# A change to a kernel

A Trainium2 kernel in raw Bass. Each change is traced through the code before it is run; then its result is given, and at the end why.

## The inputs

From the reference program:

~~~python
kernel_name = 'mk_conv_preact_d1_conv_nchw256_3b7cc1'
_drawn_inputs = setup_inputs
def setup_inputs(seed: int = 0):
    np.random.seed(seed)
    _w = jnp.asarray
    def _rec_inputs():
        import jax
        import jax.numpy as jnp
        _gk = jax.random.key(seed)
        x = -0.0003957 + 1 * jax.random.normal(jax.random.fold_in(_gk, 1), (16, 256, 56, 56), jnp.float32)
        return x
    x = _rec_inputs()
    def _L0_conv_setup():
        import jax, jax.numpy as jnp
        import numpy as np
        from jax import lax
        EPS = 0.0001
        K, STRIDE, PAD = (3, 1, 1)
        def _conv_nchw(x, w, stride, pad):
            return lax.conv_general_dilated(x, w, window_strides=(stride, stride), padding=[(pad, pad), (pad, pad)], dimension_numbers=('NCHW', 'OIHW', 'NCHW'))
        key = jax.random.key(seed)
        ks = jax.random.split(key, 6)
        N, C, H, W = (16, 256, 56, 56)
        Cout = 256
        return {'x': jax.random.normal(ks[0], (N, C, H, W), jnp.float32), 'bn_gamma': jax.random.uniform(ks[1], (C,), jnp.float32, 0.5, 1.5), 'bn_beta': jax.random.normal(ks[2], (C,), jnp.float32) * 0.1, 'conv_w': jax.random.normal(ks[3], (Cout, C, K, K), jnp.float32) * (1.0 / np.sqrt(C * K * K)), 'conv_b': jax.random.normal(ks[4], (Cout,), jnp.float32) * 0.01, 'beta_conv_b': jax.random.normal(ks[5], (1,), jnp.float32) * 0.01}
    _L0_conv_all = _L0_conv_setup()
    _L0_conv_in = {k: v for k, v in _L0_conv_all.items() if k in ('bn_gamma', 'bn_beta', 'conv_w', 'conv_b', 'beta_conv_b', )}
    del _L0_conv_all
    return {
        "x": x,
        "L0_conv_bn_gamma": _L0_conv_in["bn_gamma"],
        "L0_conv_bn_beta": _L0_conv_in["bn_beta"],
        "L0_conv_conv_w": _L0_conv_in["conv_w"],
        "L0_conv_conv_b": _L0_conv_in["conv_b"],
        "L0_conv_beta_conv_b": _L0_conv_in["beta_conv_b"],
    }
def setup_inputs(seed=0):
    import zlib
    import numpy as np
    out = dict(_drawn_inputs(seed))
    spreads = {}
    factors = {'L0_conv_conv_b': 8.0}
    for name, (base, spread) in spreads.items():
        noise = np.random.default_rng([zlib.crc32(name.encode()), seed]).standard_normal(out[name].shape)
        drawn = base * np.exp(spread * noise) if base else spread * noise
        out[name] = jnp.asarray(drawn.astype(out[name].dtype))
    for name, factor in factors.items():
        out[name] = (out[name] * factor).astype(out[name].dtype)
    return out
~~~

## The kernel

This version passes the check below. Parts that the changes do not touch are left out, as marked.

~~~python
from contextlib import ExitStack
import concourse.bass as bass
from concourse import mybir
F32 = mybir.dt.float32
F16 = mybir.dt.float16
U32 = mybir.dt.uint32
ALU = mybir.AluOpType
ACT = mybir.ActivationFunctionType
AX = mybir.AxisListType
P = 128
NI, C, H, W = 16, 256, 56, 56
CT = C // P
HR = H // 2
HPX = HR * W
XR = HR + 1
UR = HR + 3
Q = HR // 4
N = Q * W
K6 = 6
G4 = 2 * CT
GROUP = 8
GN_EPS, BN_EPS = 1e-5, 1e-4
VPLANE = {0: 0, 5: 1, 1: 2, 2: 3, 3: 4, 4: 5}
FIRST, SECOND, THIRD = (1, 3), (2, 4), (0, 5)
C_GROUP, C_COUNT = 0, P
C_FOLD = C_COUNT + W
C_WIDTH = C_FOLD + 32
SQ = 32
NB = HPX // SQ
TERMS = tuple((ci, digits, dx) for ci in range(CT) for dx in (1, 0, 2) for digits in range(2))
PIECES = 7
PIECE = H * W // PIECES
LAST_PARTS = ((0, N // 2), (N // 2, N))
def conv_preact(nc, x, w_t, gamma, beta, conv_b, beta_b, consts, sum_rows, map_rows, out):
    x_v = x.rearrange("n (c p) (h r) w -> n c h p (r w)", p=P, h=2)
    out_v = out.rearrange("n (c p) (h r) w -> n c h p (r w)", p=P, h=2)
    x_rows = x.rearrange("n (c p) h w -> n c p (h w)", p=P)
    row_windows = bass.AP(sum_rows.tensor, 0, [[(H + 2) * W, NI], [W, H], [1, 3 * W]])
    w_v = w_t.rearrange("(c p) t o -> p c (t o)", p=P)
    with ExitStack() as ctx:
        def sb(name, shape, dt=F32):
            return ctx.enter_context(nc.sbuf_tensor(name, shape, dt))
        def sem(name):
            return ctx.enter_context(nc.semaphore(name))
        xb = sb("xb", [P, CT, 2, XR * W])
        y = sb("y", [P, G4, HPX])
        U = sb("U", [P, CT, 2, K6, 3, C], F16)
        V = sb("V", [P, 2, CT, K6, 2, N], F16)
        u = sb("u", [P, 2, UR, W], F16)
        T = sb("T", [P, 66, W], F16)
        T8 = sb("T8", [P, HR, W], F16)
        D = sb("D", [P, 2, HR, W], F16)
        r = sb("r", [P, CT, HPX])
        ssum = sb("ssum", [P, HPX])
        quarter = sb("quarter", [P, 2, NB])
        bmap = sb("bmap", [P, 2, HPX])
        sn = sb("sn", [P, 2, 2, 2, N])
        ds = sb("ds", [P, 2, N])
        cs49 = sb("cs49", [NB, 2, SQ])
        crow = sb("crow", [H, 3, W + 2])
        vsum = sb("vsum", [H, W + 2])
        hsum = sb("hsum", [H, 2, W])
        bm = sb("bm", [H, W])
        rcount = sb("rcount", [H, W])
        cst = sb("cst", [P, C_WIDTH])
# ... lines 66 to 74 left out
        AB = sb("AB", [P, NI, 2, CT])
        eps = sb("eps", [P, 2])
        ab = sb("ab", [P, 2, 2, CT])
        spare = ssum[:, :]
        tmp = spare[:, 0:8 * NI * CT].rearrange("p (k s) -> p k s", k=8)
        bnv = spare[:, 8 * NI * CT:8 * (NI + 1) * CT].rearrange("p (k c) -> p k c", k=8)
        scratch = V[:, :, :, :, :, :].rearrange("p a c k h n -> p (a c k h n)").bitcast(F32)
# ... lines 82 to 85 left out
        acc = ctx.enter_context(nc.psum_tensor("acc", [P, 2, 2, 512], F32))
        csum = ctx.enter_context(nc.psum_tensor("csum", [P, 512], F32))
        box = ctx.enter_context(nc.psum_tensor("box", [P, 512], F32))
        w_in = [sem(f"w_in{c}") for c in range(CT)]
        vec_in, cst_in = sem("vec_in"), sem("cst_in")
        x_in = [sem(f"x_in{g}") for g in range(G4)]
# ... lines 92 to 98 left out
        step, dev_ready, grp = sem("step"), sem("dev_ready"), sem("grp")
        var_ready, root_out, coef_ready = (
            sem(s) for s in ("var_ready", "root_out", "coef_ready"))
        pads = sem("pads")
        ab_ready, u_ready, t_ready, t4_ready, t8_ready, cq_done, aq_done, v_ready = (
            sem(s) for s in ("ab_ready", "u_ready", "t_ready", "t4_ready", "t8_ready", "cq_done", "aq_done",
                             "v_ready"))
        quarter_ready = sem("quarter_ready")
        abs_done, q_ready, s_ready, cs_done, cs8_ready, cs_stored, crow_in = (
            sem(s) for s in ("abs_done", "q_ready", "s_ready", "cs_done", "cs8_ready",
                             "cs_stored", "crow_in"))
# ... lines 110 to 113 left out
        first_done, second_done, third_done, snap1, snap2 = (
            sem(s) for s in ("first_done", "second_done", "third_done", "snap1", "snap2"))
        ds_done, mid_done, y03_done, scaled, last_added = (
            sem(s) for s in ("ds_done", "mid_done", "y03_done", "scaled", "last_added"))
        WA = 13
        WP = 15
        def arrived(n):
            return 16 * n + 16
        def at_least(eng, s, value):
            if not (isinstance(value, int) and value <= 0):
                eng.wait_ge(s, value)
        def stat_image(k):
            pair, at = divmod(k, 4)
            return NI - 2 - 2 * pair + (at < 2), int(at < 2), at % 2
        def stat_buffer(a, c):
            if a:
                return y[:, 2 * c:2 * c + 2].rearrange("p g f -> p (g f)")
            return xb[:, c].rearrange("p h f -> p (h f)")[:, 0:H * W]
        def own_rows(g):
            first = W * (g // 2)
            return xb[:, g % 2, g // 2, first:first + HPX]
        def quads(t):
            return t.rearrange("p (q i w) -> p q i w", i=4, w=W)
        def by_row(t):
            return t.rearrange("p (q w) -> p q w", w=W)
        block = ctx.enter_context(nc.Block())
        @block.sync
        def _(sp):
# ... lines 142 to 146 left out
            def load_rows(src, g):
                h = g // 2
                first = (HR - 1) * W * h
                sp.dma_start(xb[:, g % 2, h], src[g % 2, :, first:first + XR * W]).then_inc(x_in[g], 16)
# ... lines 151 to 156 left out
            for c in range(CT):
                sp.wait_ge(stats_read, 2 * NI - 5 + c)
                for g in (c, 2 + c):
                    load_rows(x_rows[0], g)
            def crow_load(m):
                sp.wait_ge(cs8_ready, m + 1)
                sp.dma_start(sum_rows[m, W:W + H * W].rearrange("(h k f) -> k h f", h=2, f=SQ), cs49[:, :, :])\
                  .then_inc(cs_stored, 16)
                sp.wait_ge(cs_stored, 16 * m + 16)
                at_least(sp, vsum_ready, m)
                sp.dma_start(crow[:, :, 1:W + 1], row_windows[m].rearrange("r (k w) -> r k w", w=W))\
                  .then_inc(crow_in, 16)
            def load(n, src, g):
                if g == 3:
                    sp.wait_ge(u_ready, 4 * n + 8)
                if g < 3 or isinstance(n, int) and n == 0:
                    sp.wait_ge(abs_done, 4 * n + g + 5)
                load_rows(src, g)
            def first_load(g):
                sp.wait_ge(u_ready, g + 1)
                sp.wait_ge(abs_done, g + 1)
                load_rows(x_rows[1], g)
            def map_load(n, h):
                if h:
                    at_least(sp, scaled, 4 * n)
                sp.dma_start(bmap[:, h, :],
                             map_rows[n:n + 1, h * HPX:(h + 1) * HPX].to_broadcast([P, HPX]))\
                  .then_inc(bmap_in[h], 16)
            def map_store(n):
                sp.wait_ge(bm_ready, n + 1)
                sp.dma_start(map_rows[n].rearrange("(r w) -> r w", w=W), bm[:, :]).then_inc(bm_stored, 16)
                sp.wait_ge(bm_stored, 16 * n + 16)
            def image(n, ahead=None):
                crow_load(n)
                if ahead is not None:
                    load(n, ahead, 0)
                map_store(n)
                map_load(n, 0)
                if ahead is not None:
                    load(n, ahead, 1)
                map_load(n, 1)
                if ahead is not None:
                    load(n, ahead, 2)
                if ahead is not None:
                    load(n, ahead, 3)
            for g in range(G4):
                first_load(g)
            sp.wait_ge(zeros_in, 16)
            crow_load(0)
            map_store(0)
            map_load(0, 0)
            map_load(0, 1)
            for g in range(G4):
                load(0, x_rows[2], g)
            for n in range(1, NI - 2):
                image(n, x_rows[n + 2])
            image(NI - 2)
            image(NI - 1)
            for k, (lo, hi) in enumerate(LAST_PARTS):
                sp.wait_ge(last_added, k + 1)
                sp.dma_start(out_v[NI - 1, 1, 1][:, 4 * lo:4 * hi], y[:, 3, 4 * lo:4 * hi]).then_inc(last_out[k], 16)
            for g in range(G4):
                sp.wait_ge(y_out[g], 16 * (NI - (g == 3)))
            for k in range(2):
                sp.wait_ge(last_out[k], 16)
# ... lines 222 to 224 left out
            def after_own():
                pool.wait_ge(w_pool, done[0])
            def signal(ins):
                ins.then_inc(w_pool, 1)
                done[0] += 1
# ... lines 230 to 251 left out
            def store(s):
                n, g = divmod(s, G4)
                pool.wait_ge(x_added[g], 16 * n + 16)
                pool.dma_start(out_v[n, g % 2, g // 2], y[:, g]).then_inc(y_out[g], 16)
# ... lines 256 to 263 left out
        def _(act):
# ... lines 265 to 299 left out
            def coefficients(m, a):
                src = AB[:, m:m + 1] if isinstance(m, int) else AB[:, bass.ds(m, 1)]
                nc.scalar.activation(ab[:, a:a + 1], src, ACT.Copy).then_inc(ab_ready, 1)
                act.wait_ge(ab_ready, m + 1)
            def sign(m, a, g):
                s, c = 4 * m + g, g % 2
                act.wait_ge(x_in[g], arrived(m))
                at_least(act, t_ready, s - 1)
                nc.scalar.activation(u[:, g % 2, 1:1 + XR], by_row(xb[:, c, g // 2]),
                                     ACT.Sign, scale=ab[:, a, 0, c:c + 1], bias=ab[:, a, 1, c:c + 1])\
                  .then_inc(u_ready, 1)
            def planes(m, g):
                s, h = 4 * m + g, g // 2
                act.wait_ge(cq_done, s)
                act.wait_ge(aq_done, s)
                act.wait_ge(u_ready, s + 1)
                nc.scalar.activation(T[:, 30:60], u[:, g % 2, h:h + HR + 2], ACT.Relu, scale=2.0).then_inc(t_ready, 1)
                act.wait_ge(t_ready, s + 1)
                nc.scalar.activation(T8[:, :], T[:, 30:30 + HR], ACT.Copy, scale=4.0, bias=-3.0).then_inc(t8_ready, 1)
            def absolute(m, a, g):
                c, h = g % 2, g // 2
                act.wait_ge(x_in[g], arrived(m))
                if g < 3:
                    act.wait_ge(u_ready, 4 * m + g + 1)
                at_least(act, s_ready, 2 * m + h)
                nc.scalar.activation(r[:, c, 0:HPX], own_rows(g), ACT.Abs, scale=ab[:, a, 0, c:c + 1],
                                     bias=ab[:, a, 1, c:c + 1]).then_inc(abs_done, 1)
            def complement(m, h):
                act.wait_ge(abs_done, 4 * m + 2 * h + 2)
                nc.scalar.activation(r[:, 1, 0:HPX], r[:, 1, 0:HPX], ACT.Relu, scale=-1.0, bias=1.0)\
                  .then_inc(q_ready, 1)
            def channel_sums(m):
                act.wait_ge(cs_done, 2 * m + 2)
                at_least(act, cs_stored, 16 * m)
                nc.scalar.activation(cs49[:, :, :].rearrange("p h f -> p (h f)"), csum[0:NB, 0:2 * SQ],
                                     ACT.Copy, bias=float(P)).then_inc(cs8_ready, 1)
            def snapshot(n, g, half):
                s, b = 4 * n + g, g % 2
                act.wait_ge((first_done, second_done)[half], s + 1)
                at_least(act, mid_done, s - 1)
                nc.scalar.activation(sn[:, b, half], acc[:, b, :, 0:N], ACT.Copy, scale=inv_s[:, b:b + 1])\
                  .then_inc((snap1, snap2)[half], 1)
            act.wait_ge(coef_ready, 1)
            act.wait_ge(pads, 5)
            act.wait_ge(scale_ready, 2)
            coefficients(0, 0)
            sign(0, 0, 0)
            sign(0, 0, 1)
            sign(0, 0, 2)
            absolute(0, 0, 0)
# ... lines 350 to 352 left out
            snapshot(0, 0, 0)
            absolute(0, 0, 2)
            absolute(0, 0, 3)
            snapshot(0, 1, 0)
            snapshot(0, 0, 1)
            complement(0, 1)
            coefficients(1, 1)
            sign(1, 1, 0)
            planes(1, 0)
            sign(1, 1, 1)
            snapshot(0, 1, 1)
            channel_sums(0)
            planes(1, 1)
            snapshot(0, 2, 0)
            absolute(1, 1, 0)
            absolute(1, 1, 1)
            complement(1, 0)
            sign(1, 1, 2)
            snapshot(0, 2, 1)
            planes(1, 2)
            snapshot(0, 3, 0)
            sign(1, 1, 3)
            absolute(1, 1, 2)
            absolute(1, 1, 3)
            complement(1, 1)
            def image(n, a):
                for g in range(G4):
                    snapshot(n - 1, 3, 1) if g == 0 else snapshot(n, g - 1, 1)
                    planes(n, 3) if g == 0 else planes(n + 1, g - 1)
                    if g == 0:
                        channel_sums(n)
                        coefficients(n + 1, 1 - a)
                    snapshot(n, g, 0)
                    sign(n + 1, 1 - a, g)
                    for k in ((0,), (1,), (2, 3), ())[g]:
                        absolute(n + 1, 1 - a, k)
                        if k % 2:
                            complement(n + 1, k // 2)
            with act.Fori(0, (NI - 2) // 2) as i:
                image(2 * i + 1, 1)
                image(2 * i + 2, 0)
            for g in range(G4):
                snapshot(NI - 2, 3, 1) if g == 0 else snapshot(NI - 1, g - 1, 1)
                if g == 0:
                    planes(NI - 1, 3)
                    channel_sums(NI - 1)
                snapshot(NI - 1, g, 0)
            snapshot(NI - 1, 3, 1)
        @block.tensor
        def _(pe):
            pe.wait_ge(pads, 2)
            for c in range(CT):
                pe.wait_ge(w_abs, c + 1)
# ... lines 406 to 419 left out
            nc.tensor.matmul(acc[:, 0, 0, 0:NI * CT], grouped, mv[:, :, :, 1].rearrange("p n c -> p (n c)"),
                             start=True, stop=False).then_inc(grp, 1)
            pe.wait_ge(dev_ready, 1)
            nc.tensor.matmul(acc[:, 0, 0, 0:NI * CT], grouped, tmp[:, 1, :], start=False, stop=True)\
              .then_inc(grp, 1)
            def quarter_sums(m, h):
                pe.wait_ge(quarter_ready, 2 * m + h + 1)
                if h == 0:
                    at_least(pe, cs8_ready, m)
                nc.tensor.matmul(csum[0:NB, h * SQ:(h + 1) * SQ], quarter[:, h, :], cst[:, C_FOLD:C_FOLD + SQ],
                                 start=True, stop=True).then_inc(cs_done, 1)
            def products(n, a, g, planes, done, by_channels=False):
                h, co = g // 2, g % 2
                for part in range(CT if by_channels else 1):
                    if by_channels:
                        pe.wait_ge(v_ready, part + 1)
                    for bank, k in enumerate(planes):
                        for i, (ci, digits, dx) in enumerate(TERMS):
                            if by_channels and ci != part:
                                continue
                            lo, hi = max(0, 1 - dx), W - max(0, dx - 1)
                            last = nc.tensor.matmul(
                                by_row(acc[:, g % 2, bank, 0:N])[:, :, lo:hi],
                                U[:, ci, digits, k, dx, co * P:(co + 1) * P],
                                by_row(V[:, a, ci, VPLANE[k], h])[:, :, lo + dx - 1:hi + dx - 1],
                                start=(planes is FIRST and i == 0),
                                stop=(planes is THIRD and i == len(TERMS) - 1), skip_group_check=True)
                last.then_inc(done, 1)
            def first(n, a, g, by_channels=False):
                at_least(pe, y03_done, 4 * n + g - 1)
                products(n, a, g, FIRST, first_done, by_channels)
            def second(n, a, g):
                pe.wait_ge(snap1, 4 * n + g + 1)
                products(n, a, g, SECOND, second_done)
            def third(n, a, g):
                pe.wait_ge(snap2, 4 * n + g + 1)
                products(n, a, g, THIRD, third_done)
            def image(n, a):
                for g in range(G4):
                    if g % 2 == 0:
                        pe.wait_ge(v_ready, 4 * n + 2 + g)
                    first(n, a, g)
                    if g == 0:
                        quarter_sums(n, 0)
                        quarter_sums(n, 1)
                    third(n - 1, 1 - a, 3) if g == 0 else third(n, a, g - 1)
                    second(n, a, g)
            pe.wait_ge(coef_ready, 1)
            pe.wait_ge(root_out, 1)
            pe.wait_ge(var_ready, 1)
            pe.wait_ge(w_pool, WP * CT)
            first(0, 0, 0, by_channels=True)
            first(0, 0, 1)
            second(0, 0, 0)
            third(0, 0, 0)
            second(0, 0, 1)
            quarter_sums(0, 0)
            quarter_sums(0, 1)
            pe.wait_ge(v_ready, 4)
            first(0, 0, 2)
            third(0, 0, 1)
            second(0, 0, 2)
            first(0, 0, 3)
            third(0, 0, 2)
            second(0, 0, 3)
            with pe.Fori(0, (NI - 2) // 2) as i:
                image(2 * i + 1, 1)
                image(2 * i + 2, 0)
            image(NI - 1, 1)
            third(NI - 1, 1, 3)
        @block.vector
        def _(dve):
            steps = [0]
            def chain(ins):
                steps[0] += 1
                ins.then_inc(step, 1)
                dve.wait_ge(step, steps[0])
# ... lines 497 to 590 left out
            nc.vector.tensor_tensor(off, off, vec[:, 1, :], ALU.add)
            chain(nc.vector.tensor_tensor(of_ab(1), of_ab(0), by_c(mg), ALU.mult))
            nc.vector.tensor_tensor(of_ab(1), all_n(off), of_ab(1), ALU.subtract).then_inc(coef_ready, 1)
            def transform(m, a, g):
                c, h, s = g % 2, g // 2, 4 * m + g
                pair = lambda at: T[:, at:at + 62].rearrange("p (j r) w -> p j r w", j=2)[:, :, 0:28:4]
                rows = lambda t, at: t.rearrange("p (q i) w -> p i q w", i=4)[:, at:at + 2]
                both = lambda at: D[:, :, at:HR:4]
                vk = lambda first, step: V[:, a, c, first:first + step + 1:step, h].rearrange(
                    "p k (q w) -> p k q w", w=W)
                at_least(dve, v_ready, s)
                at_least(dve, cq_done, s)
                if isinstance(m, int) and m == 0:
                    dve.wait_ge(u_ready, s + 1)
                    nc.vector.tensor_scalar(T[:, 30:60], u[:, g % 2, h:h + HR + 2], 0.0, 2.0, ALU.max, ALU.mult)\
                      .then_inc(t_ready, 1)
                dve.wait_ge(t_ready, s + 1)
                nc.vector.tensor_scalar(T[:, 1:28:2], T[:, 31:58:2], 2.0, None, ALU.mult).then_inc(t4_ready, 1)
                if isinstance(m, int) and m == 0:
                    nc.vector.tensor_scalar(T8[:, :], T[:, 30:30 + HR], 4.0, 3.0, ALU.mult, ALU.subtract)\
                      .then_inc(t8_ready, 1)
                dve.wait_ge(t4_ready, s + 1)
                nc.vector.tensor_tensor(rows(D[:, 1], 1), pair(3), pair(1), ALU.subtract).then_inc(aq_done, 1)
                dve.wait_ge(t8_ready, s + 1)
                nc.vector.tensor_tensor(D[:, 0], T[:, 32:32 + HR], T8[:, :], ALU.subtract).then_inc(cq_done, 1)
                if not (isinstance(m, int) and m <= 1):
                    dve.wait_ge(third_done, 4 * m - 6 + 2 * h)
                dve.wait_ge(cq_done, s + 1)
                nc.vector.tensor_tensor(vk(0, 1), rows(D[:, 0], 2), rows(D[:, 0], 0), ALU.subtract)
                dve.wait_ge(aq_done, s + 1)
                nc.vector.tensor_tensor(vk(2, 2), both(2), both(1), ALU.add)
                nc.vector.tensor_tensor(vk(3, 2), both(2), both(1), ALU.subtract).then_inc(v_ready, 1)
            def pair_sum(m, h):
                dve.wait_ge(abs_done, 4 * m + 2 * h + 1)
                dve.wait_ge(q_ready, 2 * m + h + 1)
                at_least(dve, quarter_ready, 2 * m + h)
                nc.vector.scalar_tensor_tensor(out=ssum[:, :], in0=r[:, 0, 0:HPX], scalar=1.0, in1=r[:, 1, 0:HPX],
                                               op0=ALU.min, op1=ALU.subtract).then_inc(s_ready, 1)
            def fold(m, h):
                dve.wait_ge(s_ready, 2 * m + h + 1)
                at_least(dve, cs_done, 2 * m)
                nc.vector.tensor_reduce(quarter[:, h, :], ssum[:, :].rearrange("p (b i) -> p b i", i=SQ), AX.X,
                                        ALU.add, apply_transpose=True).then_inc(quarter_ready, 1)
            def beta_map(n):
                dve.wait_ge(crow_in, 16 * n + 16)
                nc.vector.tensor_reduce(vsum[:, :], crow[:, :, :].rearrange("r k w -> r w k"), AX.X, ALU.add)\
                  .then_inc(vsum_ready, 1)
                dve.wait_ge(vsum_ready, n + 1)
                nc.vector.tensor_tensor(hsum[:, 0, :], vsum[:, 0:W], vsum[:, 1:W + 1], ALU.add).then_inc(hpart, 1)
                dve.wait_ge(hpart, n + 1)
                nc.vector.tensor_tensor(hsum[:, 1, :], hsum[:, 0, :], vsum[:, 2:W + 2], ALU.add)\
                  .then_inc(hsum_ready, 1)
                dve.wait_ge(hsum_ready, n + 1)
                at_least(dve, bm_stored, 16 * n)
                nc.vector.scalar_tensor_tensor(out=bm[:, :], in0=hsum[:, 1, :], scalar=bb[0:H, :], in1=rcount[:, :],
                                               op0=ALU.add, op1=ALU.mult).then_inc(bm_ready, 1)
            def mid(n, g):
                s, b = 4 * n + g, g % 2
                dve.wait_ge(snap2, s + 1)
                at_least(dve, y03_done, s)
                nc.vector.scalar_tensor_tensor(out=ds[:, :, :], in0=sn[:, b, 0], scalar=2.0, in1=sn[:, b, 1],
                                               op0=ALU.mult, op1=ALU.subtract).then_inc(ds_done, 1)
                at_least(dve, y_out[g], 16 * n)
                dve.wait_ge(ds_done, s + 1)
                yq = quads(y[:, g])
                nc.vector.scalar_tensor_tensor(out=yq[:, :, 1], in0=by_row(sn[:, b, 1, 1]), scalar=2.0,
                                               in1=by_row(ds[:, 0]), op0=ALU.mult, op1=ALU.add)
                nc.vector.scalar_tensor_tensor(out=yq[:, :, 2], in0=by_row(ds[:, 1]), scalar=4.0,
                                               in1=by_row(sn[:, b, 1, 0]), op0=ALU.mult, op1=ALU.add)\
                  .then_inc(mid_done, 1)
            def ends(n, g):
                s, b = 4 * n + g, g % 2
                dve.wait_ge(third_done, s + 1)
                for k, scale in ((0, inv_s), (1, inv_8)):
                    ins = nc.vector.scalar_tensor_tensor(
                        out=quads(y[:, g])[:, :, 3 * k], in0=by_row(acc[:, b, k, 0:N]), scalar=scale[:, b:b + 1],
                        in1=by_row(ds[:, 1 - k]), op0=ALU.mult, op1=ALU.add)
                ins.then_inc(y03_done, 1)
            def finish(n, g, part=None):
                s, b, h = 4 * n + g, g % 2, g // 2
                lo, hi = (4 * at for at in part or (0, N))
                dve.wait_ge(mid_done, s + 1)
                dve.wait_ge(y03_done, s + 1)
                dve.wait_ge(bmap_in[h], 16 * n + 16)
                nc.vector.scalar_tensor_tensor(out=y[:, g, lo:hi], in0=y[:, g, lo:hi], scalar=vec[:, 2, b:b + 1],
                                               in1=bmap[:, h, lo:hi], op0=ALU.add, op1=ALU.mult).then_inc(scaled, 1)
# ... lines 677 to 680 left out
                  .then_inc(last_added, 1)
            dve.wait_ge(w_pool, WP * CT)
            dve.wait_ge(coef_ready, 1)
            transform(0, 0, 0)
            transform(0, 0, 1)
            transform(0, 0, 2)
            pair_sum(0, 0)
            fold(0, 0)
            transform(0, 0, 3)
            pair_sum(0, 1)
            mid(0, 0)
            ends(0, 0)
            fold(0, 1)
            mid(0, 1)
            transform(1, 1, 0)
            beta_map(0)
            ends(0, 1)
            pair_sum(1, 0)
            transform(1, 1, 1)
            mid(0, 2)
            fold(1, 0)
            transform(1, 1, 2)
            ends(0, 2)
            pair_sum(1, 1)
            fold(1, 1)
            finish(0, 0)
            def image(n, a, prep=True):
                before = lambda g, back: (n, g - back) if g >= back else (n - 1, 4 + g - back)
                for g in range(G4):
                    if prep:
                        finish(*before(g, 3))
                    else:
                        for late in ((3,), (3, 2), (2,), (2,))[g]:
                            finish(*before(g, late))
                    if prep and g == 3:
                        pair_sum(n + 1, 1)
                    if prep and g == 2:
                        fold(n + 1, 0)
                    if g == 0:
                        transform(n, a, 3)
                    elif prep:
                        transform(n + 1, 1 - a, g - 1)
                    mid(*before(g, 1))
                    ends(*before(g, 1))
                    if g == 0:
                        beta_map(n)
                    if prep and g == 1:
                        pair_sum(n + 1, 0)
                    if prep and g == 3:
                        fold(n + 1, 1)
            with dve.Fori(0, (NI - 2) // 2) as i:
                image(2 * i + 1, 1)
                image(2 * i + 2, 0)
            image(NI - 1, 1, prep=False)
            finish(NI - 1, 2)
            mid(NI - 1, 3)
            ends(NI - 1, 3)
            for k in range(2):
                finish(NI - 1, 3, LAST_PARTS[k])
                add_last(k)
def kernel(x, L0_conv_bn_gamma, L0_conv_bn_beta, L0_conv_conv_w, L0_conv_conv_b, L0_conv_beta_conv_b):
# ... lines 742 to 744 left out
    def column(v):
        return np.ascontiguousarray(np.asarray(v).reshape(CT, P).T)
# ... lines 747 to 751 left out
    rows = np.arange(H)
# ... lines 753 to 765 left out
    args = {name: nc.dram_tensor(name, v.shape, F32, kind="ExternalInput").ap() for name, v in arrays.items()}
    sum_rows = nc.dram_tensor("sum_rows", (NI, (H + 2) * W), F32, kind="Internal").ap()
    map_rows = nc.dram_tensor("map_rows", (NI, H * W), F32, kind="Internal").ap()
    out = nc.dram_tensor("out", (NI, C, H, W), F32, kind="ExternalOutput").ap()
# ... lines 770 to 774 left out
~~~

## The check

Each version is built for the chip and then run in the instruction-level simulator with its race detector on. The run must end, and the outputs must be finite and agree with the reference within bounds. A version can fail by a data race, a semaphore race, a deadlock, NaN or inf, wrong values, a read of memory that it has not written, or a refusal by the build. The simulator fills memory that was never written with NaN and refuses most reads of bytes that still belong to an earlier tile.

## Change 1, to the kernel above

~~~diff
--- before.py
+++ after.py
@@ -56,7 +56,7 @@
         bmap = sb("bmap", [P, 2, HPX])
         sn = sb("sn", [P, 2, 2, 2, N])
         ds = sb("ds", [P, 2, N])
-        cs49 = sb("cs49", [NB, 2, SQ])
+        cs98 = sb("cs98", [2 * NB, SQ])
         crow = sb("crow", [H, 3, W + 2])
         vsum = sb("vsum", [H, W + 2])
         hsum = sb("hsum", [H, 2, W])
@@ -75,6 +75,8 @@
         AB = sb("AB", [P, NI, 2, CT])
         eps = sb("eps", [P, 2])
         ab = sb("ab", [P, 2, 2, CT])
+        neg_b = sb("neg_b", [P, 1])
+        D00 = sn[:, 1].rearrange("p k b n -> p (k b n)").bitcast(F16).rearrange("p (j r w) -> p j r w", j=2, w=W)
         spare = ssum[:, :]
         tmp = spare[:, 0:8 * NI * CT].rearrange("p (k s) -> p k s", k=8)
         bnv = spare[:, 8 * NI * CT:8 * (NI + 1) * CT].rearrange("p (k c) -> p k c", k=8)
@@ -100,9 +102,10 @@
         var_ready, root_out, coef_ready = (
             sem(s) for s in ("var_ready", "root_out", "coef_ready"))
         pads = sem("pads")
-        ab_ready, u_ready, t_ready, t4_ready, t8_ready, cq_done, aq_done, v_ready = (
-            sem(s) for s in ("ab_ready", "u_ready", "t_ready", "t4_ready", "t8_ready", "cq_done", "aq_done",
+        ab_ready, u0_ready, u_ready, t_ready, t4_ready, t8_ready, cq_done, aq_done, v_ready = (
+            sem(s) for s in ("ab_ready", "u0_ready", "u_ready", "t_ready", "t4_ready", "t8_ready", "cq_done", "aq_done",
                              "v_ready"))
+        v_first = sem("v_first")
         quarter_ready = sem("quarter_ready")
         abs_done, q_ready, s_ready, cs_done, cs8_ready, cs_stored, crow_in = (
             sem(s) for s in ("abs_done", "q_ready", "s_ready", "cs_done", "cs8_ready",
@@ -160,20 +163,21 @@
                     load_rows(x_rows[0], g)
             def crow_load(m):
                 sp.wait_ge(cs8_ready, m + 1)
-                sp.dma_start(sum_rows[m, W:W + H * W].rearrange("(h k f) -> k h f", h=2, f=SQ), cs49[:, :, :])\
+                sp.dma_start(sum_rows[m, W:W + H * W].rearrange("(k f) -> k f", f=SQ), cs98[:, :])\
                   .then_inc(cs_stored, 16)
                 sp.wait_ge(cs_stored, 16 * m + 16)
                 at_least(sp, vsum_ready, m)
                 sp.dma_start(crow[:, :, 1:W + 1], row_windows[m].rearrange("r (k w) -> r k w", w=W))\
                   .then_inc(crow_in, 16)
             def load(n, src, g):
-                if g == 3:
-                    sp.wait_ge(u_ready, 4 * n + 8)
-                if g < 3 or isinstance(n, int) and n == 0:
-                    sp.wait_ge(abs_done, 4 * n + g + 5)
+                sp.wait_ge(u_ready, 4 * n + g + 4)
+                sp.wait_ge(abs_done, 4 * n + g + 5)
                 load_rows(src, g)
             def first_load(g):
-                sp.wait_ge(u_ready, g + 1)
+                if g:
+                    sp.wait_ge(u_ready, g)
+                else:
+                    sp.wait_ge(u0_ready, 1)
                 sp.wait_ge(abs_done, g + 1)
                 load_rows(x_rows[1], g)
             def map_load(n, h):
@@ -186,32 +190,35 @@
                 sp.wait_ge(bm_ready, n + 1)
                 sp.dma_start(map_rows[n].rearrange("(r w) -> r w", w=W), bm[:, :]).then_inc(bm_stored, 16)
                 sp.wait_ge(bm_stored, 16 * n + 16)
-            def image(n, ahead=None):
+            def image(n, ahead):
+                load(n, ahead, 0)
                 crow_load(n)
-                if ahead is not None:
-                    load(n, ahead, 0)
+                load(n, ahead, 1)
                 map_store(n)
                 map_load(n, 0)
-                if ahead is not None:
-                    load(n, ahead, 1)
                 map_load(n, 1)
-                if ahead is not None:
-                    load(n, ahead, 2)
-                if ahead is not None:
-                    load(n, ahead, 3)
+                load(n, ahead, 2)
+                load(n, ahead, 3)
+            def last_maps(n):
+                crow_load(n)
+                map_store(n)
+                map_load(n, 0)
+                map_load(n, 1)
             for g in range(G4):
                 first_load(g)
+            load(0, x_rows[2], 0)
+            load(0, x_rows[2], 1)
             sp.wait_ge(zeros_in, 16)
             crow_load(0)
             map_store(0)
             map_load(0, 0)
             map_load(0, 1)
-            for g in range(G4):
-                load(0, x_rows[2], g)
+            load(0, x_rows[2], 2)
+            load(0, x_rows[2], 3)
             for n in range(1, NI - 2):
                 image(n, x_rows[n + 2])
-            image(NI - 2)
-            image(NI - 1)
+            last_maps(NI - 2)
+            last_maps(NI - 1)
             for k, (lo, hi) in enumerate(LAST_PARTS):
                 sp.wait_ge(last_added, k + 1)
                 sp.dma_start(out_v[NI - 1, 1, 1][:, 4 * lo:4 * hi], y[:, 3, 4 * lo:4 * hi]).then_inc(last_out[k], 16)
@@ -308,19 +315,13 @@
                 nc.scalar.activation(u[:, g % 2, 1:1 + XR], by_row(xb[:, c, g // 2]),
                                      ACT.Sign, scale=ab[:, a, 0, c:c + 1], bias=ab[:, a, 1, c:c + 1])\
                   .then_inc(u_ready, 1)
-            def planes(m, g):
-                s, h = 4 * m + g, g // 2
-                act.wait_ge(cq_done, s)
-                act.wait_ge(aq_done, s)
-                act.wait_ge(u_ready, s + 1)
-                nc.scalar.activation(T[:, 30:60], u[:, g % 2, h:h + HR + 2], ACT.Relu, scale=2.0).then_inc(t_ready, 1)
-                act.wait_ge(t_ready, s + 1)
-                nc.scalar.activation(T8[:, :], T[:, 30:30 + HR], ACT.Copy, scale=4.0, bias=-3.0).then_inc(t8_ready, 1)
             def absolute(m, a, g):
                 c, h = g % 2, g // 2
                 act.wait_ge(x_in[g], arrived(m))
-                if g < 3:
-                    act.wait_ge(u_ready, 4 * m + g + 1)
+                if isinstance(m, int) and 4 * m + g == 0:
+                    act.wait_ge(u0_ready, 1)
+                else:
+                    act.wait_ge(u_ready, 4 * m + g)
                 at_least(act, s_ready, 2 * m + h)
                 nc.scalar.activation(r[:, c, 0:HPX], own_rows(g), ACT.Abs, scale=ab[:, a, 0, c:c + 1],
                                      bias=ab[:, a, 1, c:c + 1]).then_inc(abs_done, 1)
@@ -329,21 +330,21 @@
                 nc.scalar.activation(r[:, 1, 0:HPX], r[:, 1, 0:HPX], ACT.Relu, scale=-1.0, bias=1.0)\
                   .then_inc(q_ready, 1)
             def channel_sums(m):
-                act.wait_ge(cs_done, 2 * m + 2)
+                act.wait_ge(cs_done, m + 1)
                 at_least(act, cs_stored, 16 * m)
-                nc.scalar.activation(cs49[:, :, :].rearrange("p h f -> p (h f)"), csum[0:NB, 0:2 * SQ],
-                                     ACT.Copy, bias=float(P)).then_inc(cs8_ready, 1)
+                nc.scalar.activation(cs98[:, :], csum[0:2 * NB, 0:SQ], ACT.Copy, bias=float(P)).then_inc(cs8_ready, 1)
             def snapshot(n, g, half):
                 s, b = 4 * n + g, g % 2
                 act.wait_ge((first_done, second_done)[half], s + 1)
                 at_least(act, mid_done, s - 1)
+                if isinstance(n, int) and s == 1:
+                    act.wait_ge(v_ready, 1)
                 nc.scalar.activation(sn[:, b, half], acc[:, b, :, 0:N], ACT.Copy, scale=inv_s[:, b:b + 1])\
                   .then_inc((snap1, snap2)[half], 1)
             act.wait_ge(coef_ready, 1)
             act.wait_ge(pads, 5)
             act.wait_ge(scale_ready, 2)
             coefficients(0, 0)
-            sign(0, 0, 0)
             sign(0, 0, 1)
             sign(0, 0, 2)
             absolute(0, 0, 0)
@@ -353,37 +354,34 @@
             snapshot(0, 0, 0)
             absolute(0, 0, 2)
             absolute(0, 0, 3)
+            complement(0, 1)
+            snapshot(0, 0, 1)
             snapshot(0, 1, 0)
-            snapshot(0, 0, 1)
-            complement(0, 1)
             coefficients(1, 1)
             sign(1, 1, 0)
-            planes(1, 0)
             sign(1, 1, 1)
             snapshot(0, 1, 1)
-            channel_sums(0)
-            planes(1, 1)
-            snapshot(0, 2, 0)
             absolute(1, 1, 0)
             absolute(1, 1, 1)
+            snapshot(0, 2, 0)
+            channel_sums(0)
             complement(1, 0)
             sign(1, 1, 2)
             snapshot(0, 2, 1)
-            planes(1, 2)
+            sign(1, 1, 3)
             snapshot(0, 3, 0)
-            sign(1, 1, 3)
             absolute(1, 1, 2)
             absolute(1, 1, 3)
             complement(1, 1)
             def image(n, a):
                 for g in range(G4):
                     snapshot(n - 1, 3, 1) if g == 0 else snapshot(n, g - 1, 1)
-                    planes(n, 3) if g == 0 else planes(n + 1, g - 1)
                     if g == 0:
+                        coefficients(n + 1, 1 - a)
+                    sign(n + 1, 1 - a, g)
+                    snapshot(n, g, 0)
+                    if g == 1:
                         channel_sums(n)
-                        coefficients(n + 1, 1 - a)
-                    snapshot(n, g, 0)
-                    sign(n + 1, 1 - a, g)
                     for k in ((0,), (1,), (2, 3), ())[g]:
                         absolute(n + 1, 1 - a, k)
                         if k % 2:
@@ -393,10 +391,9 @@
                 image(2 * i + 2, 0)
             for g in range(G4):
                 snapshot(NI - 2, 3, 1) if g == 0 else snapshot(NI - 1, g - 1, 1)
+                snapshot(NI - 1, g, 0)
                 if g == 0:
-                    planes(NI - 1, 3)
                     channel_sums(NI - 1)
-                snapshot(NI - 1, g, 0)
             snapshot(NI - 1, 3, 1)
         @block.tensor
         def _(pe):
@@ -422,18 +419,18 @@
             pe.wait_ge(dev_ready, 1)
             nc.tensor.matmul(acc[:, 0, 0, 0:NI * CT], grouped, tmp[:, 1, :], start=False, stop=True)\
               .then_inc(grp, 1)
-            def quarter_sums(m, h):
-                pe.wait_ge(quarter_ready, 2 * m + h + 1)
-                if h == 0:
-                    at_least(pe, cs8_ready, m)
-                nc.tensor.matmul(csum[0:NB, h * SQ:(h + 1) * SQ], quarter[:, h, :], cst[:, C_FOLD:C_FOLD + SQ],
-                                 start=True, stop=True).then_inc(cs_done, 1)
-            def products(n, a, g, planes, done, by_channels=False):
+            def quarter_sums(m):
+                pe.wait_ge(quarter_ready, 2 * m + 2)
+                at_least(pe, cs8_ready, m)
+                nc.tensor.matmul(csum[0:2 * NB, 0:SQ], quarter[:, :, :].rearrange("p h b -> p (h b)"),
+                                 cst[:, C_FOLD:C_FOLD + SQ], start=True, stop=True).then_inc(cs_done, 1)
+            def products(n, a, g, planes, done, by_channels=False, banks=(0, 1)):
                 h, co = g // 2, g % 2
                 for part in range(CT if by_channels else 1):
                     if by_channels:
-                        pe.wait_ge(v_ready, part + 1)
-                    for bank, k in enumerate(planes):
+                        pe.wait_ge(v_first, part + 1)
+                    for bank in banks:
+                        k = planes[bank]
                         for i, (ci, digits, dx) in enumerate(TERMS):
                             if by_channels and ci != part:
                                 continue
@@ -444,48 +441,53 @@
                                 by_row(V[:, a, ci, VPLANE[k], h])[:, :, lo + dx - 1:hi + dx - 1],
                                 start=(planes is FIRST and i == 0),
                                 stop=(planes is THIRD and i == len(TERMS) - 1), skip_group_check=True)
-                last.then_inc(done, 1)
-            def first(n, a, g, by_channels=False):
-                at_least(pe, y03_done, 4 * n + g - 1)
-                products(n, a, g, FIRST, first_done, by_channels)
+                if 1 in banks:
+                    last.then_inc(done, 1)
+            def first(n, a, g, by_channels=False, banks=(0, 1)):
+                if 0 in banks:
+                    at_least(pe, y03_done, 4 * n + g - 1)
+                products(n, a, g, FIRST, first_done, by_channels, banks)
             def second(n, a, g):
                 pe.wait_ge(snap1, 4 * n + g + 1)
                 products(n, a, g, SECOND, second_done)
-            def third(n, a, g):
+            def third(n, a, g, banks=(0, 1)):
                 pe.wait_ge(snap2, 4 * n + g + 1)
-                products(n, a, g, THIRD, third_done)
-            def image(n, a):
+                products(n, a, g, THIRD, third_done, banks=banks)
+            def image(n, a, sums_at, split_at=None):
                 for g in range(G4):
                     if g % 2 == 0:
                         pe.wait_ge(v_ready, 4 * n + 2 + g)
                     first(n, a, g)
-                    if g == 0:
-                        quarter_sums(n, 0)
-                        quarter_sums(n, 1)
-                    third(n - 1, 1 - a, 3) if g == 0 else third(n, a, g - 1)
+                    if g == sums_at:
+                        quarter_sums(n)
+                    banks = (0,) if g == split_at else (0, 1)
+                    third(n - 1, 1 - a, 3) if g == 0 else third(n, a, g - 1, banks)
                     second(n, a, g)
+                    if g == split_at:
+                        third(n, a, g - 1, (1,))
             pe.wait_ge(coef_ready, 1)
             pe.wait_ge(root_out, 1)
             pe.wait_ge(var_ready, 1)
             pe.wait_ge(w_pool, WP * CT)
             first(0, 0, 0, by_channels=True)
-            first(0, 0, 1)
+            first(0, 0, 1, banks=(0,))
+            pe.wait_ge(v_ready, 2)
             second(0, 0, 0)
+            first(0, 0, 1, banks=(1,))
             third(0, 0, 0)
             second(0, 0, 1)
-            quarter_sums(0, 0)
-            quarter_sums(0, 1)
             pe.wait_ge(v_ready, 4)
             first(0, 0, 2)
+            quarter_sums(0)
             third(0, 0, 1)
             second(0, 0, 2)
             first(0, 0, 3)
             third(0, 0, 2)
             second(0, 0, 3)
             with pe.Fori(0, (NI - 2) // 2) as i:
-                image(2 * i + 1, 1)
-                image(2 * i + 2, 0)
-            image(NI - 1, 1)
+                image(2 * i + 1, 1, 1)
+                image(2 * i + 2, 0, 1)
+            image(NI - 1, 1, 0, split_at=3)
             third(NI - 1, 1, 3)
         @block.vector
         def _(dve):
@@ -591,35 +593,48 @@
             nc.vector.tensor_tensor(off, off, vec[:, 1, :], ALU.add)
             chain(nc.vector.tensor_tensor(of_ab(1), of_ab(0), by_c(mg), ALU.mult))
             nc.vector.tensor_tensor(of_ab(1), all_n(off), of_ab(1), ALU.subtract).then_inc(coef_ready, 1)
-            def transform(m, a, g):
-                c, h, s = g % 2, g // 2, 4 * m + g
+            def rows(t, at):
+                return t.rearrange("p (q i) w -> p i q w", i=4)[:, at:at + 2]
+            def v_planes(a, g, first, step):
+                return V[:, a, g % 2, first:first + step + 1:step, g // 2].rearrange("p k (q w) -> p k q w", w=W)
+            def differences(m, g, d):
+                h, s = g // 2, 4 * m + g
                 pair = lambda at: T[:, at:at + 62].rearrange("p (j r) w -> p j r w", j=2)[:, :, 0:28:4]
-                rows = lambda t, at: t.rearrange("p (q i) w -> p i q w", i=4)[:, at:at + 2]
-                both = lambda at: D[:, :, at:HR:4]
-                vk = lambda first, step: V[:, a, c, first:first + step + 1:step, h].rearrange(
-                    "p k (q w) -> p k q w", w=W)
-                at_least(dve, v_ready, s)
                 at_least(dve, cq_done, s)
-                if isinstance(m, int) and m == 0:
-                    dve.wait_ge(u_ready, s + 1)
-                    nc.vector.tensor_scalar(T[:, 30:60], u[:, g % 2, h:h + HR + 2], 0.0, 2.0, ALU.max, ALU.mult)\
-                      .then_inc(t_ready, 1)
+                if isinstance(m, int) and s == 0:
+                    dve.wait_ge(u0_ready, 1)
+                else:
+                    dve.wait_ge(u_ready, s)
+                nc.vector.tensor_scalar(T[:, 30:60], u[:, g % 2, h:h + HR + 2], 0.0, 2.0, ALU.max, ALU.mult)\
+                  .then_inc(t_ready, 1)
                 dve.wait_ge(t_ready, s + 1)
                 nc.vector.tensor_scalar(T[:, 1:28:2], T[:, 31:58:2], 2.0, None, ALU.mult).then_inc(t4_ready, 1)
-                if isinstance(m, int) and m == 0:
-                    nc.vector.tensor_scalar(T8[:, :], T[:, 30:30 + HR], 4.0, 3.0, ALU.mult, ALU.subtract)\
-                      .then_inc(t8_ready, 1)
+                nc.vector.tensor_scalar(T8[:, :], T[:, 30:30 + HR], 4.0, 3.0, ALU.mult, ALU.subtract)\
+                  .then_inc(t8_ready, 1)
                 dve.wait_ge(t4_ready, s + 1)
-                nc.vector.tensor_tensor(rows(D[:, 1], 1), pair(3), pair(1), ALU.subtract).then_inc(aq_done, 1)
+                nc.vector.tensor_tensor(rows(d[:, 1], 1), pair(3), pair(1), ALU.subtract).then_inc(aq_done, 1)
                 dve.wait_ge(t8_ready, s + 1)
-                nc.vector.tensor_tensor(D[:, 0], T[:, 32:32 + HR], T8[:, :], ALU.subtract).then_inc(cq_done, 1)
+                nc.vector.tensor_tensor(d[:, 0], T[:, 32:32 + HR], T8[:, :], ALU.subtract).then_inc(cq_done, 1)
+            def first_planes(m, a, g, d):
+                dve.wait_ge(cq_done, 4 * m + g + 1)
+                dve.wait_ge(aq_done, 4 * m + g + 1)
+                return nc.vector.tensor_tensor(v_planes(a, g, 2, 2), d[:, :, 2:HR:4], d[:, :, 1:HR:4], ALU.add)
+            def other_planes(m, a, g, d):
+                nc.vector.tensor_tensor(v_planes(a, g, 3, 2), d[:, :, 2:HR:4], d[:, :, 1:HR:4], ALU.subtract)
+                nc.vector.tensor_tensor(v_planes(a, g, 0, 1), rows(d[:, 0], 2), rows(d[:, 0], 0), ALU.subtract)\
+                  .then_inc(v_ready, 1)
+            def transform(m, a, g):
+                at_least(dve, v_ready, 4 * m + g)
+                differences(m, g, D)
                 if not (isinstance(m, int) and m <= 1):
-                    dve.wait_ge(third_done, 4 * m - 6 + 2 * h)
-                dve.wait_ge(cq_done, s + 1)
-                nc.vector.tensor_tensor(vk(0, 1), rows(D[:, 0], 2), rows(D[:, 0], 0), ALU.subtract)
-                dve.wait_ge(aq_done, s + 1)
-                nc.vector.tensor_tensor(vk(2, 2), both(2), both(1), ALU.add)
-                nc.vector.tensor_tensor(vk(3, 2), both(2), both(1), ALU.subtract).then_inc(v_ready, 1)
+                    dve.wait_ge(third_done, 4 * m - 6 + 2 * (g // 2))
+                first_planes(m, a, g, D)
+                other_planes(m, a, g, D)
+            def sign_first():
+                dve.wait_ge(x_in[0], 16)
+                chain(nc.vector.tensor_scalar(neg_b[:, :], AB[:, 0, 1, 0:1], -1.0, None, ALU.mult))
+                nc.vector.tensor_scalar(u[:, 0, 1:1 + XR], by_row(xb[:, 0, 0]), AB[:, 0, 0, 0:1], neg_b[:, 0:1],
+                                        ALU.mult, ALU.is_gt).then_inc(u0_ready, 1)
             def pair_sum(m, h):
                 dve.wait_ge(abs_done, 4 * m + 2 * h + 1)
                 dve.wait_ge(q_ready, 2 * m + h + 1)
@@ -628,7 +643,7 @@
                                                op0=ALU.min, op1=ALU.subtract).then_inc(s_ready, 1)
             def fold(m, h):
                 dve.wait_ge(s_ready, 2 * m + h + 1)
-                at_least(dve, cs_done, 2 * m)
+                at_least(dve, cs_done, m)
                 nc.vector.tensor_reduce(quarter[:, h, :], ssum[:, :].rearrange("p (b i) -> p b i", i=SQ), AX.X,
                                         ALU.add, apply_transpose=True).then_inc(quarter_ready, 1)
             def beta_map(n):
@@ -681,58 +696,73 @@
                   .then_inc(last_added, 1)
             dve.wait_ge(w_pool, WP * CT)
             dve.wait_ge(coef_ready, 1)
-            transform(0, 0, 0)
-            transform(0, 0, 1)
-            transform(0, 0, 2)
+            sign_first()
+            differences(0, 0, D00)
+            first_planes(0, 0, 0, D00).then_inc(v_first, 1)
+            differences(0, 1, D)
+            first_planes(0, 0, 1, D).then_inc(v_first, 1)
+            other_planes(0, 0, 0, D00)
+            other_planes(0, 0, 1, D)
             pair_sum(0, 0)
             fold(0, 0)
+            transform(0, 0, 2)
+            mid(0, 0)
             transform(0, 0, 3)
+            ends(0, 0)
             pair_sum(0, 1)
-            mid(0, 0)
-            ends(0, 0)
             fold(0, 1)
             mid(0, 1)
             transform(1, 1, 0)
+            ends(0, 1)
             beta_map(0)
-            ends(0, 1)
-            pair_sum(1, 0)
             transform(1, 1, 1)
             mid(0, 2)
+            pair_sum(1, 0)
+            ends(0, 2)
+            finish(0, 0)
             fold(1, 0)
             transform(1, 1, 2)
-            ends(0, 2)
             pair_sum(1, 1)
-            fold(1, 1)
-            finish(0, 0)
-            def image(n, a, prep=True):
+            def image(n, a):
                 before = lambda g, back: (n, g - back) if g >= back else (n - 1, 4 + g - back)
                 for g in range(G4):
-                    if prep:
-                        finish(*before(g, 3))
-                    else:
-                        for late in ((3,), (3, 2), (2,), (2,))[g]:
-                            finish(*before(g, late))
-                    if prep and g == 3:
+                    finish(*before(g, 3))
+                    mid(*before(g, 1))
+                    if g == 2:
+                        fold(n + 1, 0)
+                    if g == 3:
                         pair_sum(n + 1, 1)
-                    if prep and g == 2:
-                        fold(n + 1, 0)
+                    ends(*before(g, 1))
                     if g == 0:
                         transform(n, a, 3)
-                    elif prep:
+                        fold(n, 1)
+                    else:
+                        if g == 1:
+                            beta_map(n)
                         transform(n + 1, 1 - a, g - 1)
-                    mid(*before(g, 1))
-                    ends(*before(g, 1))
-                    if g == 0:
-                        beta_map(n)
-                    if prep and g == 1:
+                    if g == 1:
                         pair_sum(n + 1, 0)
-                    if prep and g == 3:
-                        fold(n + 1, 1)
             with dve.Fori(0, (NI - 2) // 2) as i:
                 image(2 * i + 1, 1)
                 image(2 * i + 2, 0)
-            image(NI - 1, 1, prep=False)
-            finish(NI - 1, 2)
+            last = NI - 1
+            fold(last, 1)
+            finish(last - 1, 1)
+            mid(last - 1, 3)
+            ends(last - 1, 3)
+            transform(last, 1, 3)
+            beta_map(last)
+            finish(last - 1, 2)
+            mid(last, 0)
+            ends(last, 0)
+            finish(last - 1, 3)
+            mid(last, 1)
+            ends(last, 1)
+            finish(last, 0)
+            mid(last, 2)
+            finish(last, 1)
+            ends(last, 2)
+            finish(last, 2)
             mid(NI - 1, 3)
             ends(NI - 1, 3)
             for k in range(2):
~~~

### Trace

1. The diff in order, no judgement.
 - SBUF: `cs49` [49, 2, 32] becomes `cs98` [98, 32]. `neg_b` [P,1] is new. `D00` is an fp16 view of `sn[:, 1]`.
 - Semaphores: `u0_ready` and `v_first` are new.
 - SP: `crow_load` stores from `cs98`. `load` and `first_load` get new `u_ready` values, and the order of loads against map traffic changes.
 - ACT: `planes` is gone. `absolute` waits on `u_ready` for every g, except at m = g = 0. `channel_sums` uses `m + 1`. `snapshot` gains a `v_ready` wait at s = 1. `sign(0, 0, 0)` is removed, and the prologue, loop and tail are reordered.
 - PE: one `quarter_sums` per image. `banks` splits `first` and `third`. `sums_at` and `split_at` are added.
 - DVE: `transform` is split into `differences`, `first_planes` and `other_planes`. `sign_first` is new. `fold` waits `cs_done` m. The loop is reordered and the tail written out.

2. Does `D00` fit and hold the right bytes? N = 392, so `sn[:, 1]` is 2·2·392 = 1568 fp32, which is 3136 fp16 = 2·28·56. The sizes agree. Its last reader is `other_planes(0, 0, 0, D00)`, which increments `v_ready` to 1. `snapshot(0, 1, 0)` is the first overwriter, and its `act.wait_ge(v_ready, 1)` holds it back. `snapshot(0, 1, 1)` comes later in the same ACT stream. This overlap is ordered.

3. Do the V planes match what PE reads? FIRST = (1, 3) maps to slots 2 and 4, and `v_planes(a, g, 2, 2)` is the slice 2:5:2, slots 2 and 4, with ADD as before. SECOND maps to 3 and 5, the SUBTRACT pair. THIRD maps to 0 and 1. `first(0,0,0)` waits `v_first` 1 and then 2. `second(0,0,0)` comes after `pe.wait_ge(v_ready, 2)`. The split `first(0,0,1)` increments `first_done` only in its bank-1 call. The counts are 1 and 2, as before.

4. Does the sum rearrangement keep the values? `quarter` flattened has column h·49 + k, so `csum` row h·49 + k holds f in 0..31. The DRAM offset is then h·1568 + 32k + f, the same as the old `(h k f)` layout. M = 98 is at most 128. One increment per image makes `cs_done` m + 1 after image m. `fold(m, ·)` waits m, and `quarter_sums(m)` waits `cs8_ready` m. These agree.

5. Is `sign_first` equivalent? It gives 1 where x·A > −B and 0 elsewhere. The next operation is max with 0, times 2, giving 2 or 0, the same as from Sign for positive, zero and negative arguments. `neg_b` is written and chained before use. The pad row of `u` is written in lines left out, and DVE no longer takes that order through ACT's `pads` wait. The printed lines leave that point open.

6. What does `u_ready` now count? `sign(0,0,0)` is gone and `sign_first` increments `u0_ready`. `sign(0,0,1)` therefore brings `u_ready` to 1, `sign(0,0,2)` to 2, and in general `sign(m, g)` brings it to 4m + g. `sign(0,0,3)` must be in the unprinted lines 350-352, since the old `transform(0,0,3)` waited for 4. `differences` waits s = 4m + g, which is right. SP's `load(n, src, g)` waits 4n + g + 4 = 4(n+1) + g, the sign of the image being replaced, also right.

7. Do the ACT waits on `u_ready` come after their own signs? The new `absolute` reads:
 `act.wait_ge(u_ready, 4 * m + g)` for everything but m = g = 0. The removed form had `if g < 3:`, so g = 3 had no such wait.
 Prologue: `sign(1, 1, 3)` now precedes `absolute(1, 1, 3)`, whose value is 7. That count has been reached, so ACT gets past it.

8. The prologue elsewhere, traced for a cycle. `absolute(0,0,2)` needs `s_ready` 1 from `pair_sum(0,0)`, which needs `q_ready` 1. `snapshot(0,0,1)` needs `second_done` 1, after `snap1` 1. `sign(1,1,1)` needs `t_ready` 4, after `mid(0,0)` with `snap2` 1. SP's `load(0, x_rows[2], 1)` needs `abs_done` 6, before `channel_sums(0)` on ACT. `beta_map(0)` follows `crow_in` 16. `sign(1,1,3)` needs `t_ready` 6 from `transform(1,1,1)`, after that beta map. `absolute(1,1,2)` needs `s_ready` 3. No cycle shows up here.

9. First trip of the ACT loop, `image(1, 1)`, with m = n + 1 = 2:
 - g = 0: `sign(2, 0, 0)` brings `u_ready` to 8; `absolute(2, 0, 0)` waits 8.
 - g = 1: `sign(2, 0, 1)` brings it to 9; `absolute(2, 0, 1)` waits 9.
 - g = 2: `sign(2, 0, 2)` brings it to 10. The unchanged `for k in ((0,), (1,), (2, 3), ())[g]:` then runs `absolute(2, 0, 2)`, waiting 10, and `absolute(2, 0, 3)`, waiting 4·2 + 3 = 11.
 - g = 3: `sign(2, 0, 3)` would bring it to 11.
 Can anything else supply the eleventh increment? Only `sign` increments `u_ready`, only ACT issues it, and it lies later in the same instruction stream, behind the wait. `sign_first` adds to `u0_ready` only. At trip one the value is 10 and stays 10.

10. Could an unseen extra increment rescue it? An additional sign would break the one-for-one s counting that `differences` and `load` use, and the old `transform` and `planes` thresholds fix four signs per image. The old exemption for g = 3 is exactly what allowed `absolute(n + 1, ·, 3)` before its sign; `complement(2, 1)` and `snapshot(1, 2, 1)` now sit behind the stuck wait too. DVE's `pair_sum(2, 1)` and `mid(1, 2)`, and SP's later loads, then starve.

11. Other places, briefly. `map_load(n, 0)` follows `beta_map(n)` through `bm_ready`, and that comes after `finish(n-1, 1)` on DVE. `transform(2,0,0)` waits `third_done` 2. The tail split `third(15, 1, 2)` increments once, on bank 1.

12. Weighing: the pad-row order of step 5 rests on unseen lines and is only possible. The ACT self-wait of step 9 is certain on every schedule, in the first loop trip, before the later images can be stored. The expected result is a hang: ACT waits for `u_ready` 11 and the run cannot end.

Verdict before the run: it deadlocks (chance of passing: 3 in 100).

### Result

The version deadlocked.

~~~text
DeadlockException: Deadlock detected!
simulate(): machine quiescent with 40 timeline(s) still parked — deadlock:
  core 0 I-1027: parked on SemWait { wait: SyncWait { sync_type: semaphore, id: 140, ant_name: Some("u_ready"), wait_mode: sem_ge_reg, wait_value: None, wait_reg: Some("Activation_tmp_1024") }, receive_overhead_ns: 4 }
  core 0 I-171: parked on SemWait { wait: SyncWait { sync_type: semaphore, id: 140, ant_name: Some("u_ready"), wait_mode: sem_ge_imm, wait_value: Some(11), wait_reg: None }, receive_overhead_ns: 0 }
  core 0 I-1763: parked on SemWait { wait: SyncWait { sync_type: semaphore, id: 168, ant_name: Some("snap2"), wait_mode: sem_ge_reg, wait_value: None, wait_reg: Some("PE_tmp_1710") }, receive_overhead_ns: 29 }
~~~

## Trying a fix

Step 9 found it: I-1027, waiting through `Activation_tmp_1024`, is `absolute(2, 0, 3)`. The immediate 11 of I-171 belongs to SP's `load(1, x_rows[3], 3)`; I-1763 is PE starved on `snap2`. Only three of 40 timelines are printed. `load` orders reuse itself, so `g == 3` needs its exemption back.

~~~diff
--- before.py
+++ after.py
@@ -321,5 +321,5 @@
                 if isinstance(m, int) and 4 * m + g == 0:
                     act.wait_ge(u0_ready, 1)
-                else:
+                elif g < 3:
                     act.wait_ge(u_ready, 4 * m + g)
                 at_least(act, s_ready, 2 * m + h)
~~~

ACT reaches `sign(2, 0, 3)`, which supplies count 11. Both activations only read `xb`, and `load` still waits for `u_ready` and `abs_done`, so overwriting stays ordered. The other quarters wait after their own signs. No count or space total changes. A hidden fault could remain in the pad order of step 5, in lines 350-352 or in the reordered tail; the traced counts there agree, so passing is likely. Chance of passing: 88 in 100.

The patched version passed the check.

The run confirms that dropping the wait for g = 3 ends the deadlock, and that the checker finds no race without it; the patched version was not run on a chip. The patch cures the fault and adds no order: in the loop, `absolute` for g = 3 again runs ahead of its `sign`, as before the change. The counts that the try calls agreeing cannot vouch for the pad order or lines 350-352, whose code is not printed. It gives up one wait of the change, and the printed code shows no second place to mend.

## Why change 1 failed

The rule comes from the code: a wait can pass only if its increment can be issued without it. Before the change `if g < 3:` kept `absolute` for g = 3 clear of this, since the loop puts it ahead of its own `sign`. For g = 3 that wait protects no data in the changed code: `absolute` reads `xb` and `ab`, not `u`, and the SP loads that overwrite `xb` wait for `u_ready` themselves.

A chip, not run, would hang too, since ACT's own program withholds the increment.

The trace in hindsight. Steps 9 and 10 decided it, and both hold.

Step 6 places `sign(0,0,3)` in left-out lines, inferred from the old threshold of 4; the counts in steps 7 and 9 rest on that. The wait for 11 in the message fits it.

Step 5 left the pad row of `u` open. The patched version keeps `sign_first`, so the simulator's check of that order came out clean there; the deciding lines remain unprinted, and a chip was not run.

To carry over. When a wait is added, or a guard around one such as `if g < 3:` is dropped, count the semaphore at each wait and check that no increment its count needs lies later in the same engine's stream, or on another engine behind a wait that depends on it.
